# A change to a kernel

A Trainium2 kernel in raw Bass. Each change is traced through the code before it is run; then its result is given, and at the end why.

## The inputs

The reference program's inputs, by name, type and shape:

~~~text
L0_attn_x: float32 [4, 1024, 256]
L0_attn_w_qkv: float32 [768, 256]
L0_attn_w_out: float32 [256, 256]
L0_ffn_wqkv: float32 [2, 256, 1536]
L0_ffn_q_scale: float32 [2, 64]
L0_ffn_k_scale: float32 [2, 64]
L0_ffn_wo: float32 [2, 512, 256]
L0_ffn_ln_g: float32 [2, 256]
L0_ffn_ln_b: float32 [2, 256]
L0_ffn_w1: float32 [2, 256, 1364]
L0_ffn_b1: float32 [2, 1364]
L0_ffn_w2: float32 [2, 682, 256]
L0_ffn_b2: float32 [2, 256]
~~~

## The kernel

This version passes the check below. Parts that the changes do not touch are left out, as marked.

~~~python
from contextlib import ExitStack
import numpy as np
import concourse.bass as bass
from concourse import mybir
F32 = mybir.dt.float32
F32R = mybir.dt.float32r
ALU = mybir.AluOpType
ACT = mybir.ActivationFunctionType
AX_X = mybir.AxisListType.X
P = 128
B, L, D = 4, 1024, 256
KD = D // P
TILES = L // P
G_HEADS, G_DIM = 16, 16
UNITS = B * G_HEADS // 2
CH = 512
EPS = 1e-5
STORES = 2 * KD + KD
def flat(ap):
    return ap.rearrange("o p n -> (o p) n")
def apart(eng, passed):
    eng.sem_inc(passed, 1)
def prepare_tokens(nc, wt, x, wqkv_t, rope, ident_in, xnt, qs_dram, ks_dram, v_dram, stored):
    with ExitStack() as ctx:
        sb = lambda n, s, d=F32: ctx.enter_context(nc.sbuf_tensor(n, s, d))
        ps = lambda n, s: ctx.enter_context(nc.psum_tensor(n, s, F32))
# ... lines 27 to 32 stand in the diff
        moments = sb("moments", [P, 2, 4, 2])
# ... lines 34 to 40 stand in the diff
        split = sb("split", [P, 2, 4, 2, CH], F32R)
        v_sb = sb("v_sb", [P, 2, 4, D])
        ps_x = [ps(f"ps_x{k}", [P, CH]) for k in range(KD)]
        ps_qk = [ps(f"ps_qk{k}", [P, CH]) for k in range(2)]
        ps_v = [ps(f"ps_v{k}", [P, CH]) for k in range(2)]
        ps_t = [ps(f"ps_t{k}", [P, CH]) for k in range(2)]
        dve_passed, pool_passed = sem("a_dve_passed"), sem("a_pool_passed")
        consts_in = sem("consts_in")
        x_loaded = [sem(f"x_loaded{c}") for c in range(2)]
        half_set = sem("half_set")
        stats_done = sem("stats_done")
        moments_done = sem("moments_done")
        eps_added = sem("eps_added")
# ... lines 54 to 61 stand in the diff
        rope_cos = sem("rope_cos")
        rope_sin = sem("rope_sin")
        rope_sum = sem("rope_sum")
# ... lines 65 to 70 stand in the diff
                def load(i, c):
                    src = x[bass.ds(i, 1), c * CH:(c + 1) * CH, :].rearrange("o (t p) n -> p (o t) n", p=P)
                    sp.dma_start(x_in[:, c, :, :], src).then_inc(x_loaded[c], 16)
                def store(i, c):
                    sp.wait_ge(low_done, 8 * i + 4 * c + 4)
                    for part, dram in ((0, qs_dram), (1, ks_dram)):
                        for f in range(KD):
                            dst = dram[bass.ds(2 * i + f, 1), :, :, :, c * CH:(c + 1) * CH].rearrange("o h d s n -> (o h d) s n")
                            sp.dma_start(dst, split[:, c, 2 * part + f, :, :].bitcast(F32)).then_inc(stored[c], 16)
                    sp.wait_ge(v_copied, 8 * i + 4 * c + 4)
                    for f in range(KD):
                        dst = v_dram[bass.ds(2 * i + f, 1), c * 4:c * 4 + 4, :, :].rearrange("o t p n -> p (o t) n")
                        sp.dma_start(dst, v_sb[:, c, :, f * P:(f + 1) * P]).then_inc(stored[c], 16)
                load(0, 0)
                sp.dma_start(ident[:, :], ident_in).then_inc(consts_in, 16)
                sp.dma_start(wqkv[:, :, :], wqkv_t.rearrange("(k p) n -> p k n", p=P)).then_inc(consts_in, 16)
                sp.dma_start(table[:, :, :, :], rope.rearrange("(t p) s n -> p t s n", p=P)).then_inc(consts_in, 16)
                load(0, 1)
                def load_next(i):
                    for c in range(2):
                        sp.wait_ge(xn_done, 8 * i + 4 * c + 4)
                        load(i + 1, c)
                load_next(0)
                with sp.Fori(0, B - 2) as i:
                    store(i, 0)
                    load_next(i + 1)
                    store(i, 1)
                for i in (B - 2, B - 1):
                    for c in range(2):
                        store(i, c)
            @block.gpsimd
            def _(pool):
                nc.gpsimd.memset(half[:, :], -0.5).then_inc(half_set, 1)
                nc.gpsimd.memset(xnt[:, :, :, 0:1], 0.0).then_inc(half_set, 1)
                pool.wait_ge(half_set, 2)
                def inverse_deviation(i, c):
                    pool.wait_ge(moments_done, 8 * i + 4 * c + 4)
                    apart(pool, pool_passed)
                    nc.gpsimd.tensor_scalar(rstd[:, c, :], moments[:, c, :, 1], EPS, None, ALU.add).then_inc(eps_added, 1)
                    pool.wait_ge(eps_added, 2 * i + c + 1)
# ... lines 111 to 124 stand in the diff
                                pool.wait_ge(qk_turned, 8 * i + t - 1)
                            elif not isinstance(i, int) or i:
                                pool.wait_ge(qk_turned, 8 * i + t - 1)
                            nc.gpsimd.tensor_tensor(qkr[:, t % 2, :], roped[:, t % 2, :], turned[:, t % 2, :],
                                                    ALU.add).then_inc(rope_sum, 1)
                            if not last and t in (1, 4):
                                inverse_deviation(i + 1, t // 4)
                inverse_deviation(0, 0)
                inverse_deviation(0, 1)
                if wt:
                    pool.wait_ge(rstd_done, 2)
                    wt.clear(nc)
                body(0, False)
                with pool.Fori(1, B - 1) as i:
                    body(i, False)
                body(B - 1, True)
            @block.vector
            def _(dve):
                def normalise(i, c):
                    dve.wait_ge(x_loaded[c], 16 * i + 16)
                    for t in range(4):
                        nc.vector.bn_stats(stats[:, c, t, :], x_in[:, c, t, :]).then_inc(stats_done, 1)
                    dve.wait_ge(stats_done, 8 * i + 4 * c + 4)
                    apart(dve, dve_passed)
                    for t in range(4):
                        nc.vector.bn_aggr(moments[:, c, t, :], stats[:, c, t, :]).then_inc(moments_done, 1)
                def scale(i, c, before):
                    dve.wait_ge(rstd_done, 2 * i + c + 1)
                    if before:
                        dve.wait_ge(x_turned, 4 * i + 2 * c - 2)
                    for t in range(4):
                        nc.vector.tensor_scalar(xn[:, c, t, :], x_in[:, c, t, :], moments[:, c, t, 0:1],
                                                rstd[:, c, t:t + 1], ALU.subtract, ALU.mult).then_inc(xn_done, 1)
                def rotate(i, t, first):
                    dve.wait_ge(qk_mm, 8 * i + t + 1)
                    if t >= 2 or not first:
                        dve.wait_ge(rope_sum, 8 * i + t - 1)
                    src = ps_qk[t % 2][:, :].rearrange("p (h n) -> p h n", n=G_DIM)
                    cos = table[:, t, 0, :].rearrange("p (o n) -> p o n", o=1).broadcast_to([P, 2 * G_HEADS, G_DIM])
                    sin = table[:, t, 1, :].rearrange("p (o n) -> p o n", o=1)
                    a = roped[:, t % 2, :].rearrange("p (h n) -> p h n", n=G_DIM)
                    r = turned[:, t % 2, :].rearrange("p (h n) -> p h n", n=G_DIM)
                    hd = G_DIM // 2
                    nc.vector.tensor_tensor(a, src, cos, ALU.mult)
                    nc.vector.tensor_tensor(r[:, :, 0:hd], src[:, :, hd:], sin[:, :, 0:hd].broadcast_to([P, 2 * G_HEADS, hd]), ALU.mult)
                    nc.vector.tensor_tensor(r[:, :, hd:], src[:, :, 0:hd], sin[:, :, hd:].broadcast_to([P, 2 * G_HEADS, hd]),
                                            ALU.mult).then_inc(rope_sin, 1)
                def low(i, t):
                    dve.wait_ge(high_done, 8 * i + t + 1)
# ... lines 174 to 181 stand in the diff
                        elif not first:
                            low(i - 1, TILES - 1)
                        if not last and t in (1, 4):
                            normalise(i + 1, t // 4)
                        if not last and t in (3, 6):
                            scale(i + 1, t // 4, True)
                    if last:
                        low(i, TILES - 1)
                normalise(0, 0)
                normalise(0, 1)
# ... lines 192 to 197 stand in the diff
                body(B - 1, False, True)
            @block.scalar
# ... lines 200 to 210 stand in the diff
                    for t in range(TILES):
                        c = t // 4
                        if t % 4 == 0 and not first:
                            act.wait_ge(stored[c], 16 * STORES * i)
                        act.wait_ge(v_mm, 8 * i + t + 1)
# ... lines 216 to 226 stand in the diff
                body(B - 1, False, True)
            @block.tensor
            def _(pe):
                def turn_x(i, c, first):
# ... lines 231 to 236 stand in the diff
                        mm.then_inc(x_turned, 1)
                def project(i, t, first):
                    c, s = t // 4, slice((t % 4) * P, (t % 4 + 1) * P)
                    if t % 4 == 0:
                        pe.wait_ge(xs_done, 4 * i + 2 * c + 2)
# ... lines 242 to 252 stand in the diff
                    if t >= 2 or not first:
                        pe.wait_ge(low_done, 8 * i + t - 1)
                    for f in range(4):
                        mm = nc.tensor.transpose(ps_t[t % 2][:, f * P:(f + 1) * P], qkr[:, t % 2, f * P:(f + 1) * P], ident[:, :])
                    mm.then_inc(qk_turned, 1)
                def body(i, first, last):
                    if first:
                        turn_x(i, 0, True)
                    for t in range(TILES):
# ... lines 262 to 268 stand in the diff
                        elif not first:
                            turn_qk(i - 1, TILES - 1, False)
# ... lines 271 to 276 stand in the diff
                body(B - 1, False, True)
def global_attention(nc, wt, ident_in, qs_dram, ks_dram, v_dram, stored, o_dram, o_stored):
    with ExitStack() as ctx:
        sb = lambda n, s, d=F32: ctx.enter_context(nc.sbuf_tensor(n, s, d))
        ps = lambda n, s: ctx.enter_context(nc.psum_tensor(n, s, F32))
        sem = lambda n: ctx.enter_context(nc.semaphore(n))
        NB = 4
        BLOCK, PAIRS, TERMS, ROWS = 4 * G_DIM, 2 * G_DIM, 3 * G_DIM, 3 * G_DIM + 2
        ident = sb("g_ident", [P, P])
        q_st, k_st = zip(*[[sb(f"{n}_st{u}", [2 * BLOCK, L], F32R) for n in "qk"] for u in range(NB)])
        maxima = sb("maxima", [P, 2, 2, TILES, 2])
        row_max = sb("row_max", [P, 2, TILES])
        zeros = sb("zeros", [P, 2, TILES])
        max_hl = sb("max_hl", [P, 2, 2, TILES], F32R)
        max_rows = sb("max_rows", [4 * TILES, P])
        v_st = sb("v_st", [P, TILES, 2 * NB, 2 * G_DIM])
        v_in = sb("v_in", [P, TILES, P])
        probs = sb("probs", [P, 4, 2, L])
        o_sb = sb("o_sb", [P, 2, CH])
        ps_st = [ps(f"ps_st{j}", [P, L]) for j in range(2)]
        ps_m = [ps(f"ps_m{k}", [P, CH]) for k in range(3)]
        ps_o = ps("ps_o", [P, CH])
        pool_passed = sem("g_pool_passed")
        ident_loaded = sem("g_ident_loaded")
        v_ones = sem("v_ones")
        k_ones = sem("k_ones")
        qk_in = [sem(f"qk_in{u}") for u in range(NB)]
        v_loaded = sem("v_loaded")
        v_placed = sem("v_placed")
        m_ready = sem("m_ready")
        m_used = sem("m_used")
        max_found = sem("max_found")
        max_high = sem("max_high")
        split_done = sem("split_done")
        rows_in = [sem(f"rows_in{u}") for u in range(NB)]
        st_ready = sem("st_ready")
        exp_done = sem("exp_done")
        pv_done = sem("pv_done")
        o_copied = sem("o_copied")
        HALF = 2 * TILES
        TURN = 6
        TURNED = HALF + 4 * (TURN - 4)
        USES = 2 * HALF + 1
        LEAD = USES + HALF
        M_BANKS = 3
        ITERS = UNITS // NB
        LOADS = 16 * 8
        def products(n, kt):
            return 2 * (TILES * n + kt + 1)
        def side(e):
            return 1 - e // 2 % 2
        def rows(j, n):
            return slice(BLOCK * j, BLOCK * j + n)
        def bank(base, use):
            return ps_m[((base if isinstance(base, int) else LEAD) + use) % M_BANKS]
        def turned_at(n):
            if isinstance(n, int) and n == 0:
                return 2 * HALF
            return LEAD + USES * (n - 1) + (HALF if isinstance(n, int) and n == UNITS - 1 else TURNED)
        with nc.Block() as block:
            @block.sync
            def _(sp):
                def load(i, u, first=False):
                    for j in range(2):
                        head, at = 2 * u + j, BLOCK * j
                        src = qs_dram[bass.ds(i, 1), head, :, :, :].rearrange("o d s n -> (o d s) n")
                        sp.dma_start(q_st[u][at:at + PAIRS, :].bitcast(F32), src).then_inc(qk_in[u], 16)
                        src = ks_dram[bass.ds(i, 1), head, :, 0, :].rearrange("o d n -> (o d) n")
                        sp.dma_start(k_st[u][at:at + PAIRS, :].bitcast(F32),
                                     src.unsqueeze(1).broadcast_to([G_DIM, 2, L])).then_inc(qk_in[u], 16)
                        if first:
                            sp.wait_ge(k_ones, 2 * u + j + 1)
                        for dst, dram, s in ((q_st, qs_dram, 0), (k_st, ks_dram, 1)):
                            src = dram[bass.ds(i, 1), head, :, s, :].rearrange("o d n -> (o d) n")
                            sp.dma_start(dst[u][at + PAIRS:at + TERMS, :].bitcast(F32), src).then_inc(qk_in[u], 16)
                def load_v(i):
                    sp.dma_start(v_in[:, :, :], v_dram[bass.ds(i, 1), :, :, :].rearrange("o t p n -> p (o t) n")).then_inc(v_loaded, 16)
                def place_rows(i, u):
                    sp.wait_ge(m_used, turned_at(NB * i + u) + 1)
                    for j in range(2):
                        sp.dma_start(q_st[u][BLOCK * j + TERMS:BLOCK * j + ROWS, :].bitcast(F32),
                                     max_rows[j * 2 * TILES:(j + 1) * 2 * TILES, :]).then_inc(rows_in[u], 16)
                def store_o(i, u):
                    sp.wait_ge(o_copied, NB * i + u + 1)
                    dst = o_dram[bass.ds(NB * i + u, 1), :, :].rearrange("o p n -> (o p) n")
                    sp.dma_start(dst, o_sb[:, u % 2, :]).then_inc(o_stored[u % 2], 16)
                def body(i, first, last):
                    for u in range(NB):
# ... lines 365 to 370 left out
                        elif not last:
                            place_rows(i + 1, 0)
                        if not last:
# ... lines 374 to 378 left out
                    if last:
# ... lines 380 to 403 left out
            def _(pool):
                for cols in (slice(0, 1), slice(1 + G_DIM, 2 * G_DIM)):
                    nc.gpsimd.memset(v_st[:, :, :, cols], 1.0).then_inc(v_ones, 1)
                def place_v(i, kt):
                    pool.wait_ge(v_loaded, 16 * i + 16)
                    apart(pool, pool_passed)
                    nc.gpsimd.tensor_copy(v_st[:, kt, :, 1:1 + G_DIM], v_in[:, kt, :].rearrange("p (e n) -> p e n", n=G_DIM)).then_inc(v_placed, 1)
                def split_maxima(n):
# ... lines 412 to 416 left out
                    nc.gpsimd.tensor_tensor(max_hl[:, :, 1, :], row_max[:, :, :], max_hl[:, :, 0, :], ALU.subtract).then_inc(split_done, 1)
                def body(i, last):
                    for u in range(NB):
                        n = NB * i + u
                        if not last or u + 1 < NB:
                            pool.wait_ge(v_placed, TILES * (i + 1))
                            split_maxima(n + 1)
                        if not last:
# ... lines 425 to 441 left out
            def _(pe):
# ... lines 443 to 464 left out
                def scores(n, kt, u, j, h):
# ... lines 466 to 469 left out
                    mm = nc.tensor.matmul(ps_st[j][:, h * CH:(h + 1) * CH], k_st[u][r, kt * P:(kt + 1) * P],
                                          q_st[u][r, h * CH:(h + 1) * CH], start=True, stop=True)
                    if h == 1:
                        mm.then_inc(st_ready, 1)
                def product(n, kt, i, u, part):
# ... lines 475 to 480 left out
                    for j in range(2):
                        for h in range(2):
                            r = 32 * (2 * j + h)
                            mm = nc.tensor.matmul(ps_o[r:r + 32, q], v_st[:, kt, 2 * u + j, :],
                                                  probs[:, kt % 4, j, h * CH + q.start:h * CH + q.stop], start=(kt == 0 and part == 0), stop=(kt == TILES - 1 and part == 1))
                    mm.then_inc(pv_done, 1)
# ... lines 487 to 502 left out
                def body(i, first, last):
                    for u in range(NB):
# ... lines 505 to 508 left out
                        more1, more2 = not last or u + 1 < NB, not last or u + 2 < NB
# ... lines 510 to 530 left out
                        if last and u == NB - 1:
# ... lines 532 to 544 left out
            def _(dve):
# ... lines 546 to 562 left out
                def body(i, last):
                    for u in range(NB):
                        n = NB * i + u
                        base = LEAD + USES * n
                        more1, more2 = not last or u + 1 < NB, not last or u + 2 < NB
# ... lines 568 to 591 left out
            def _(act):
                def copy_o(n, i, u):
# ... lines 594 to 596 left out
                    nc.scalar.copy(o_sb[:, u % 2, :], ps_o[:, :]).then_inc(o_copied, 1)
                def body(i, first, last):
# ... lines 599 to 612 left out
                    if last:
# ... lines 614 to 621 left out
HEADS, HDIM = 8, 64
INNER = HEADS * HDIM
HID = int(D * 4 * 2 / 3)
CHUNKS = B * L // CH
# ... lines 626 to 634 left out
class Weights:
    def __init__(self, ctx, nc, wqkv, wo, ln_g, ln_b, w1, b1, w2, b2, mask_in, ident_in):
        sb = lambda n, s, d=F32: ctx.enter_context(nc.sbuf_tensor(n, s, d))
        per = lambda n, s: [sb(f"{n}{l}", s) for l in range(DEPTH)]
        sem = lambda n: ctx.enter_context(nc.semaphore(n))
        self.dram = dict(wqkv=wqkv, wo=wo, ln_g=ln_g, ln_b=ln_b, w1=w1, b1=b1, w2=w2, b2=b2, mask=mask_in, ident=ident_in)
        self.wqkv = [sb(f"wqkv_{n}", [P, KD, 3 * INNER], F32R) for n in ("high", "low")]
        self.w1 = [sb(f"w1_{n}", [P, KD, (2 * FT + 1) * P], F32R) for n in ("high", "low")]
        self.wo = sb("wo_l", [P, INNER // P, D])
        self.w2 = sb("w2_l", [P, FT + 1, D])
# ... lines 645 to 653 left out
        self.wqkv_dram = nc.dram_tensor("wqkv_raw", (DEPTH, D, 3 * INNER), F32, kind="Internal").ap()
        self.w1_dram = nc.dram_tensor("w1_raw", (DEPTH, D, 2 * HID), F32, kind="Internal").ap()
# ... lines 656 to 664 left out
    def clear(self, nc):
        nc.gpsimd.memset(self.w1[1][:, :, 2 * FT * P:].bitcast(F32), 0.0).then_inc(self.set, 1)
# ... lines 667 to 669 left out
        nc.gpsimd.memset(self.mean_w[:, :], 1.0 / D).then_inc(self.set, 1)
        nc.gpsimd.memset(self.parity[:, 0:1], 0.0)
        nc.gpsimd.memset(self.parity[:, 1:2], 1.0).then_inc(self.set, 1)
    def copy_raw(self, sp):
        sp.dma_start(self.wqkv_dram, self.dram["wqkv"]).then_inc(self.raw, 16)
        sp.dma_start(self.w1_dram, self.dram["w1"]).then_inc(self.raw, 16)
    def load_wqkv(self, sp, l):
        sp.dma_start(self.wqkv[1][:, :, :].bitcast(F32), self.wqkv_dram[l].rearrange("(k p) n -> p k n", p=P)).then_inc(self.wqkv_in, 16)
    def load_wo(self, sp, l):
        sp.dma_start(self.wo[:, :, :], self.dram["wo"][l].rearrange("(k p) n -> p k n", p=P)).then_inc(self.wo_in, 16)
    def load_w1(self, sp, l):
        for k in range(KD):
            rows = self.w1_dram[l, k * P:(k + 1) * P, :]
            dst = self.w1[1][:, k, :].bitcast(F32)
# ... lines 684 to 689 left out
    def early_x(self, c):
        if c < 2:
            return self.tables[0].rearrange("p (e a) b n -> p e (a b n)", e=2)[:, c, :].rearrange("p (t n) -> p t n", n=D)
        if c < 4:
            return self.tables[1].rearrange("p (e a) b n -> p e (a b n)", e=2)[:, c - 2, :].rearrange("p (t n) -> p t n", n=D)
        return self.rope[c - 4].rearrange("p k n -> p (k n)").rearrange("p (t n) -> p t n", n=D)
    def load_x(self, sp, x, x_in):
        for c in range(EARLY):
            src = x[c // 2, c % 2 * CH:(c % 2 + 1) * CH, :].rearrange("(t p) n -> p t n", p=P)
            sp.dma_start(self.early_x(c), src).then_inc(x_in, 16)
    def early_s(self, c):
        return self.wqkv[c // 3][:, :, c % 3 * CH:(c % 3 + 1) * CH].bitcast(F32)
# ... lines 702 to 704 left out
    def split_part(self, nc, pool, part):
        k, (w, loaded, count, high, low) = part % 2, ((self.wqkv, self.wqkv_in, 16, self.wqkv_high, self.wqkv_low),
                                                     (self.w1, self.w1_in, self.W1_LOADS, self.w1_high, self.w1_low))[part // 2]
# ... lines 708 to 710 left out
        nc.gpsimd.tensor_tensor(w[1][:, k, :], w[1][:, k, :].bitcast(F32), w[0][:, k, :], ALU.subtract).then_inc(low, 1)
        pool.wait_ge(low, k + 1)
    def load_small(self, nc, sp):
        get = lambda dst, src: sp.dma_start(dst, src).then_inc(self.small_in, 16)
# ... lines 715 to 727 left out
def local_layers(nc, wt, xpos, q_scale, k_scale, xnt, w_out_t, o_dram, o_stored, inv_dram, s_dram, s_stored, x, x_early):
    with ExitStack() as ctx:
        sb = lambda n, s, d=F32: ctx.enter_context(nc.sbuf_tensor(n, s, d))
        ps = lambda n: ctx.enter_context(nc.psum_tensor(n, [P, CH], F32))
        sem = lambda n: ctx.enter_context(nc.semaphore(n))
# ... lines 733 to 756 left out
        ps_q, ps_k, ps_v, ps_o = ps("ps_q"), ps("ps_k"), ps("ps_v"), ps("l_ps_o")
        ring = [ps(f"ring{b}") for b in range(2)]
        ffn = [ps(f"ffn{b}") for b in range(2)]
        dve_passed, pool_passed = sem("l_dve_passed"), sem("l_pool_passed")
# ... lines 761 to 806 left out
        PT, TQ, TK, SC = 0, 4, 5, 6
# ... lines 808 to 814 left out
        PLAN = ((0, 0, None, ("wqkv", 0)), (1, 0, None, None), (2, 0, 0, ("w1", 0)), ((3, CHUNKS), 0, 0, None),
                ((CHUNKS, CHUNKS + 2), 1, 0, ("wqkv", 1)), (CHUNKS + 2, 1, 1, ("w1", 1)), ((CHUNKS + 3, LAST), 1, 1, None),
                (LAST, None, 1, None), (LAST + 1, None, 1, None))
        def run(eng, body, prepare=None):
            for g, la, lf, weights in PLAN:
                if weights and weights[0] == "wqkv" and prepare:
                    prepare(*weights)
                if isinstance(g, int):
                    first = (lambda: prepare(*weights)) if weights and weights[0] == "w1" and prepare else None
# ... lines 824 to 836 left out
        with nc.Block() as block:
            @block.gpsimd
            def _(pool):
# ... lines 840 to 846 left out
                def body(g, la, lf, before_hidden=None):
                    for w in range(WPC):
# ... lines 849 to 852 left out
                        apart(pool, pool_passed)
# ... lines 854 to 868 left out
            def _(pe):
                def project(g, w, kinds):
# ... lines 871 to 873 left out
                    for n in kinds:
                        bank, done, free = ((ps_q, q_mm, roped), (ps_k, k_mm, roped), (ps_v, v_mm, v_out))[n]
                        if not isinstance(g, int) or W:
                            pe.wait_ge(free, W)
                        for e, (k, a, b) in enumerate(THREE):
                            mm = nc.tensor.matmul(bank[:, :], h[a][:, k, w * P:(w + 1) * P], wt.wqkv[b][:, k, n * INNER:(n + 1) * INNER],
                                                  start=(e == 0), stop=(e == len(THREE) - 1))
                        mm.then_inc(done, 1)
# ... lines 882 to 884 left out
                def turn_probs(W, p):
                    pe.wait_ge(p_ready, 4 * (W - 2) + p + 1)
                    ring_wait(W, PT + p)
                    for j in range(2):
                        for s in range(2):
                            mm = nc.tensor.transpose(ring[(PT + p) % 2][:, (2 * j + s) * P:(2 * j + s + 1) * P],
                                                     probs[:, 2 * p + j, s * P:(s + 1) * P], wt.ident[:, :])
                    mm.then_inc(ring_ready[(PT + p) % 2], 1)
                def values(W, w, p):
# ... lines 894 to 897 left out
                    for s, slot in enumerate(((ws - 1) % WPC, ws)):
                        for j in range(2):
                            head = 2 * p + j
                            mm = nc.tensor.matmul(ps_o[j * HDIM:(j + 1) * HDIM, p * P:(p + 1) * P],
                                                  v_ring[:, slot, head * HDIM:(head + 1) * HDIM], p_turned[:, p % 2, j, s, :],
                                                  start=(s == 0), stop=(s == 1))
                    if p == HEADS // 2 - 1:
                        mm.then_inc(pv_mm, 1)
                def turn_qk(W, s):
# ... lines 907 to 909 left out
                    for p in range(HEADS // 2):
                        mm = nc.tensor.transpose(ring[r % 2][:, p * P:(p + 1) * P], qk_n[:, s, p * P:(p + 1) * P], wt.ident[:, :])
                    mm.then_inc(ring_ready[r % 2], 1)
                def scores(W, w, half):
# ... lines 914 to 919 left out
                    for e in range(2):
                        p = 2 * half + e
                        for j in range(2):
                            head = slice(j * HDIM, (j + 1) * HDIM)
                            out = ring[j][:, 2 * e * P:(2 * e + 2) * P]
                            if ws:
                                mm = nc.tensor.matmul(out, q_t[head, p, :], k_ring[head, p, (ws - 1) * P:(ws + 1) * P], start=True, stop=True)
                            else:
                                nc.tensor.matmul(out[:, 0:P], q_t[head, p, :], k_ring[head, p, (WPC - 1) * P:], start=True, stop=True)
                                mm = nc.tensor.matmul(out[:, P:], q_t[head, p, :], k_ring[head, p, 0:P], start=True, stop=True)
                            if e:
                                mm.then_inc(ring_ready[j], 1)
                def ffn_fill(g, bank, use, operands, before_last=None):
                    if not isinstance(g, int) or (g - 2) * USES[bank] + use > 0:
                        pe.wait_ge(ffn_taken[bank], (g - 2) * USES[bank] + use)
                    for n, (a, b) in enumerate(operands):
                        if before_last and n == len(operands) - 1:
                            before_last()
                        mm = nc.tensor.matmul(ffn[bank][:, :], a, b, start=(n == 0), stop=(n == len(operands) - 1))
                    mm.then_inc(ffn_ready[bank], 1)
                def output_product(g, lf):
                    pe.wait_ge(o_out, WPC * (g - 1))
                    for m in range(KD):
                        ffn_fill(g, m, WO, [(wt.wo[:, p, m * P:(m + 1) * P], o_ring[:, bass.ds(g % 2, 1), p, :].rearrange("p o n -> p (o n)"))
                                            for p in range(HEADS // 2)])
                def shifted(src):
                    return src[:, 0, 1:], src[:, 1, 0:CH]
# ... lines 947 to 953 left out
                def hidden_tile(g, lf, f):
                    if f == 0:
                        pe.wait_ge(normed, KD * (g - 1))
                    for bank in range(2):
                        c = (bank * FT + f) * P
                        ffn_fill(g, bank, GATE + f, [(wt.w1[a][:, k, c:c + P], (f_high, f_low)[b][:, k, :]) for k, a, b in THREE])
                def tails(g, lf):
                    ffn_fill(g, 0, TAILS, [(wt.w1[a][:, k, 2 * FT * P:], (f_high, f_low)[b][:, k, :]) for k, a, b in THREE])
# ... lines 962 to 965 left out
                def project_o(c):
# ... lines 967 to 969 left out
                    for m in range(KD):
                        if c:
                            pe.wait_ge(s_copied, KD * (c - 1) + m + 1)
                        for f in range(KD):
                            mm = nc.tensor.matmul(ffn[m][:, :], w_out[:, f * D + m * P:f * D + (m + 1) * P], o_n[:, f, :], start=(f == 0), stop=(f == KD - 1))
                        mm.then_inc(s_ready, 1)
# ... lines 976 to 1047 left out
                def prepare(name, l):
                    if name == "wqkv":
# ... lines 1050 to 1056 left out
            def _(sp):
# ... lines 1058 to 1062 left out
                for s, scale in enumerate((q_scale, k_scale)):
# ... lines 1064 to 1072 left out
                for c in range(CHUNKS):
                    if c:
                        sp.wait_ge(divided, c)
                    for f in range(KD):
                        src = o_dram.rearrange("(i u) (j h r) n -> i h (u j) r n", u=4, j=2, h=2)[2 * (c // 2) + f, c % 2]
                        sp.dma_start(o_raw[:, f, :], src[:, 1:1 + G_DIM, :]).then_inc(o_in, 16)
                        src = inv_dram.rearrange("(i u) (j h) n -> i h (u j) n", u=4, j=2)[2 * (c // 2) + f, c % 2]
                        sp.dma_start(o_inv[:, f, :], src.unsqueeze(1).broadcast_to([8, G_DIM, CH])).then_inc(o_in, 16)
# ... lines 1081 to 1099 left out
            def _(act):
                def head_squares(W):
                    for s, (bank, mm) in enumerate(((ps_q, q_mm), (ps_k, k_mm))):
                        act.wait_ge(mm, W + 1)
# ... lines 1104 to 1106 left out
                def take_v(W, w):
                    act.wait_ge(v_mm, W + 1)
                    nc.scalar.copy(v_ring[:, w, :], ps_v[:, :]).then_inc(v_out, 1)
                def take_probs(W, p):
                    r = PT + p
                    act.wait_ge(ring_ready[r % 2], ring_use(W, r) + 1)
                    nc.scalar.copy(p_turned[:, p % 2, :, :, :].rearrange("p j s n -> p (j s n)"), ring[r % 2][:, :]).then_inc(ring_taken[r % 2], 1)
                def take_o(g, w):
                    act.wait_ge(pv_mm, WPC * g + w - 1)
                    chunk, ws = (g, w - 2) if w >= 2 else (g - 1, w + 2)
                    nc.scalar.copy(o_ring[:, bass.ds(chunk % 2, 1), :, ws * P:(ws + 1) * P].rearrange("p o h n -> p (o h) n"),
                                   ps_o[:, :].rearrange("p (h n) -> p h n", n=P)).then_inc(o_out, 1)
                def take_qk(W, w):
                    ws = (w - 1) % WPC
                    act.wait_ge(ring_ready[TQ % 2], ring_use(W, TQ) + 1)
                    nc.scalar.copy(q_t[:, :, :].rearrange("p h n -> p (h n)"), ring[TQ % 2][:, :]).then_inc(ring_taken[TQ % 2], 1)
                    act.wait_ge(ring_ready[TK % 2], ring_use(W, TK) + 1)
                    nc.scalar.copy(k_ring[:, :, ws * P:(ws + 1) * P], ring[TK % 2][:, :].rearrange("p (h n) -> p h n", n=P)).then_inc(ring_taken[TK % 2], 1)
# ... lines 1125 to 1132 left out
                def take_s(c):
                    if c:
                        act.wait_ge(s_stored, 16 * c)
                    for m in range(KD):
                        act.wait_ge(s_ready, KD * c + m + 1)
                        nc.scalar.copy(s_sb[:, m, :], ffn[m][:, :]).then_inc(s_copied, 1)
# ... lines 1139 to 1208 left out
                def prepare(name, l):
                    if l == 0:
                        return
                    w, loaded, count, done = ((wt.wqkv, wt.wqkv_in, 16, wt.wqkv_high) if name == "wqkv" else
                                              (wt.w1, wt.w1_in, wt.W1_LOADS, wt.w1_high))
                    act.wait_ge(loaded, count * (l + 1))
                    for k in range(KD):
                        nc.scalar.copy(w[0][:, k, :], w[1][:, k, :].bitcast(F32)).then_inc(done, 1)
# ... lines 1217 to 1221 left out
            def _(dve):
                def take_h(g, n):
                    if not isinstance(g, int) or g:
                        dve.wait_ge(v_mm, WPC * g)
                    src = lambda k, s: xnt[:, k, bass.ds(n, 1), s].rearrange("p o n -> p (o n)")
                    cols = (slice(1, 1 + CH), slice(0, CH))
                    for k in range(KD):
                        nc.vector.tensor_copy(h[0][:, k, :], src(k, cols[k])).then_inc(h_high, 1)
                    for k in range(KD):
                        dve.wait_ge(h_high, KD * g + k + 1)
                        nc.vector.tensor_tensor(h[1][:, k, :], src(k, cols[k]), h[0][:, k, :], ALU.subtract).then_inc(h_ready, 1)
                def rotate(g, w, la):
                    W = WPC * g + w
                    tab = tables[la][:, bass.ds((g % 2) * WPC + w, 1), :, :].rearrange("p o s n -> p (o s) n")
# ... lines 1236 to 1238 left out
                    for s, bank in enumerate((ps_q, ps_k)):
# ... lines 1240 to 1246 left out
                    for s, bank in enumerate((ps_q, ps_k)):
# ... lines 1248 to 1259 left out
                def mask_and_max(g, w, half):
# ... lines 1261 to 1266 left out
                    for n in range(4 * half, 4 * half + 4):
                        head, r = scored(n), SC + n // 2
                        if n % 2 == 0:
                            dve.wait_ge(ring_ready[r % 2], ring_use(W, r) + 1)
                            apart(dve, dve_passed)
                        src = ring[r % 2][:, (n % 2) * 2 * P:(n % 2 + 1) * 2 * P]
                        ins = nc.vector.tensor_tensor_reduce(pair(probs[:, head, :]), pair(src), mask, -1.0, 3.4e38, ALU.add, ALU.min, neg_max[:, head:head + 1])
# ... lines 1274 to 1285 left out
                def x_chunk(n, k, s):
                    return xnt[:, k, bass.ds(n, 1), s].rearrange("p o n -> p (o n)")
                def add_attention(g, n):
                    nc.vector.tensor_scalar(mid[:, :, 0:1], mid[:, :, CH:CH + 1], wt.parity[:, bass.ds(g % 2, 1)], None, ALU.mult).then_inc(carried, 1)
# ... lines 1290 to 1304 left out
                def shift(g, lf):
# ... lines 1306 to 1312 left out
                    for k in range(KD):
                        dve.wait_ge(f_high_done, 2 * (g - 2) + k + 1)
                        nc.vector.tensor_tensor(f_low[:, k, :], centred[:, k, :], f_high[:, k, :], ALU.subtract).then_inc(normed, 1)
# ... lines 1316 to 1328 left out
                def carry(g, n):
                    for m in range(KD):
                        dve.wait_ge(ffn_taken[1 - m], (g - 2) * USES[1 - m] + W2 + m + 1)
                    nc.vector.tensor_scalar(xnt[:, :, bass.ds((n + 1) % CHUNKS, 1), 0:1].rearrange("p k o n -> p k (o n)"),
                                            xnt[:, :, bass.ds(n, 1), CH:CH + 1].rearrange("p k o n -> p k (o n)"),
                                            wt.parity[:, bass.ds((g + 1) % 2, 1)], None, ALU.mult).then_inc(x_out, 1)
                def body(g, la, lf, before_hidden=None):
                    n = g - 2 - CHUNKS * lf if lf is not None else None
                    for w in range(WPC):
# ... lines 1338 to 1340 left out
                        if w == 0 and (not isinstance(g, int) or g < LAST):
                            nc.vector.tensor_copy(wt.mask[:, 2:3, :], wt.mask[:, bass.ds(g % 2, 1), :]).then_inc(mask_picked, 1)
# ... lines 1343 to 1387 left out
                def prepare(name, l):
                    if l == 0:
                        scale_tables(0 if name == "wqkv" else 1)
                        return
                    w, high, done = (wt.wqkv, wt.wqkv_high, wt.wqkv_low) if name == "wqkv" else (wt.w1, wt.w1_high, wt.w1_low)
                    for k in range(KD):
                        dve.wait_ge(high, KD * l + k + 1)
                        nc.vector.tensor_tensor(w[1][:, k, :], w[1][:, k, :].bitcast(F32), w[0][:, k, :], ALU.subtract).then_inc(done, 1)
# ... lines 1396 to 1410 left out
def combine(nc, wt, x, x_early, xnt, s_dram, s_stored, out):
    with ExitStack() as ctx:
        sb = lambda n, s: ctx.enter_context(nc.sbuf_tensor(n, s, F32))
        sem = lambda n: ctx.enter_context(nc.semaphore(n))
        s_late = sb("s_late", [P, CHUNKS - EARLY, KD, CH])
        x_late = sb("x_late", [P, CHUNKS - EARLY, 4, D])
        silu = sb("silu", [P, 2, KD, CH])
        gated = sb("gated", [P, 2, KD, CH])
        result = sb("result", [P, 2, 4, D])
        ps_t = [[ctx.enter_context(nc.psum_tensor(f"ps_t{c}{m}", [P, CH], F32)) for m in range(2)] for c in range(2)]
# ... lines 1421 to 1433 left out
        with nc.Block() as block:
            @block.sync
            def _(sp):
                for n in range(EARLY, CHUNKS):
                    sp.dma_start(s_late[:, n - EARLY, :, :], s_dram[n]).then_inc(s_late_in, 16)
                for n in range(EARLY, CHUNKS):
                    src = x[n // 2, n % 2 * CH:(n % 2 + 1) * CH, :].rearrange("(t p) n -> p t n", p=P)
                    sp.dma_start(x_late[:, n - EARLY, :, :], src).then_inc(x_late_in, 16)
# ... lines 1442 to 1448 left out
            def _(act):
                for n in range(CHUNKS):
                    for k in range(KD):
                        if n >= 2:
                            act.wait_ge(gated_done[k], n - 1)
                        nc.scalar.activation(silu[:, n % 2, k, :], xnt[:, k, n, 1:], ACT.Silu).then_inc(silu_done[k], 1)
# ... lines 1455 to 1489 left out
            def _(pe):
                for n in range(CHUNKS):
# ... lines 1492 to 1495 left out
                    for m in range(2):
                        for t in range(2):
                            for k in range(KD):
                                q = slice((2 * m + t) * P, (2 * m + t + 1) * P)
                                mm = nc.tensor.transpose(ps_t[n % 2][m][:, t * D + k * P:t * D + (k + 1) * P], gated[:, n % 2, k, q], wt.ident[:, :])
                        mm.then_inc(turned_back, 1)
# ... lines 1502 to 1524 left out
def gated_attention_kernel(nc, x, w_qkv_t, w_out_t, wqkv, q_scale, k_scale, wo, ln_g, ln_b, w1, b1, w2, b2,
                           rope, xpos, masks, ident, spread, out):
    with ExitStack() as ctx:
        internal = lambda n, s: nc.dram_tensor(n, s, F32, kind="Internal").ap()
        xnt = ctx.enter_context(nc.sbuf_tensor("xnt", [P, KD, CHUNKS, 1 + CH], F32))
# ... lines 1530 to 1538 left out
        with ExitStack() as layers:
            wt = Weights(layers, nc, wqkv, wo, ln_g, ln_b, w1, b1, w2, b2, masks, ident)
            prepare_tokens(nc, wt, x, w_qkv_t, rope, ident, xnt, qs_dram, ks_dram, v_dram, stored)
            global_attention(nc, wt, ident, qs_dram, ks_dram, v_dram, stored, o_dram, o_stored)
            local_layers(nc, wt, xpos, q_scale, k_scale, xnt, w_out_t, o_dram, o_stored, inv_dram, s_dram, s_stored, x, x_early)
            combine(nc, wt, x, x_early, xnt, s_dram, s_stored, out)
# ... lines 1545 to 1548 left out
def kernel(**inputs):
# ... lines 1550 to 1561 left out
    for i, (shape, dtype) in enumerate(_OUTS):
# ... lines 1563 to 1568 left out
~~~

## The check

Each version is built for the chip and then run in the instruction-level simulator with its race detector on. The run must end, and the outputs must be finite and agree with the reference within bounds. A version can fail by a data race, a semaphore race, a deadlock, NaN or inf, wrong values, a read of memory that it has not written, or a refusal by the build. The simulator fills memory that was never written with NaN and refuses most reads of bytes that still belong to an earlier tile.

## Change 1, to the kernel above

~~~diff
--- before.py
+++ after.py
@@ -27,6 +27,7 @@
         sem = lambda n: ctx.enter_context(nc.semaphore(n))
         ident = sb("a_ident", [P, P])
         wqkv = sb("a_wqkv", [P, KD, 3 * D])
+        w_parts = [w[:, :, 0:3 * D] for w in wt.wqkv]
         table = sb("a_rope", [P, TILES, 2, G_DIM])
         x_in = sb("x_in", [P, 2, 4, D])
         stats = sb("stats", [P, 2, 4, 6])
@@ -34,7 +35,7 @@
         half = sb("half", [P, 4])
         rstd = sb("rstd", [P, 2, 4])
         xn = sb("xn", [P, 2, 4, D])
-        xs = sb("xs", [P, 2, KD, CH])
+        xs = [sb("xs_high", [P, 2, KD, CH], F32R), wt.w1[0][:, :, 0:2 * CH].rearrange("p k (c n) -> p c k n", c=2)]
         roped = sb("roped", [P, 2, 2 * D])
         turned = sb("turned", [P, 2, 2 * D])
         qkr = sb("qkr", [P, 2, 2 * D])
@@ -54,8 +55,11 @@
         rstd_done = sem("rstd_done")
         xn_done = sem("xn_done")
         x_turned = sem("x_turned")
+        w_high, w_low = sem("a_w_high"), sem("a_w_low")
+        xs_high = sem("xs_high")
         xs_done = sem("xs_done")
         xnt_done = sem("xnt_done")
+        edge_done = sem("edge_done")
         qk_mm = sem("qk_mm")
         v_mm = sem("v_mm")
         v_copied = sem("v_copied")
@@ -65,6 +69,7 @@
         qk_turned = sem("qk_turned")
         high_done = sem("high_done")
         low_done = sem("low_done")
+        TERMS3 = [(k, a, b) for k in range(KD) for a, b in ((0, 0), (0, 1), (1, 0))]
         with nc.Block() as block:
             @block.sync
             def _(sp):
@@ -111,14 +116,11 @@
                     nc.gpsimd.tensor_tensor(rstd[:, c, :], rstd[:, c, :], half[:, :], ALU.pow).then_inc(rstd_done, 1)
                 def body(i, last):
                     for c in range(2):
-                        pool.wait_ge(xs_done, 4 * i + 2 * c + 2)
-                        apart(pool, pool_passed)
-                        for k in range(KD):
-                            nc.gpsimd.tensor_copy(xnt[:, k, bass.ds(2 * i + c, 1), 1:].rearrange("p o n -> p (o n)"),
-                                                  xs[:, c, k, :]).then_inc(xnt_done, 1)
                         if c == 0:
+                            pool.wait_ge(xnt_done, 4 * i + 2)
+                            apart(pool, pool_passed)
                             nc.gpsimd.tensor_copy(xnt[:, :, bass.ds(2 * i + 1, 1), 0:1].rearrange("p k o n -> p k (o n)"),
-                                                  xs[:, 0, :, CH - 1:]).then_inc(xnt_done, 1)
+                                                  xnt[:, :, bass.ds(2 * i, 1), CH:].rearrange("p k o n -> p k (o n)")).then_inc(edge_done, 1)
                         for t in range(4 * c, 4 * c + 4):
                             pool.wait_ge(rope_sin, 8 * i + t + 1)
                             if t >= 2:
@@ -174,8 +176,18 @@
                     c, s = t // 4, slice((t % 4) * P, (t % 4 + 1) * P)
                     nc.vector.tensor_tensor(split[:, c, :, 1, s], ps_t[t % 2][:, :].rearrange("p (f n) -> p f n", f=4),
                                             split[:, c, :, 0, s], ALU.subtract).then_inc(low_done, 1)
+                def x_low(i, c):
+                    for k in range(KD):
+                        dve.wait_ge(xs_high, 4 * i + 2 * c + k + 1)
+                        nc.vector.tensor_tensor(xs[1][:, c, k, :], ps_x[k][:, :], xs[0][:, c, k, :], ALU.subtract).then_inc(xs_done, 1)
                 def body(i, first, last):
+                    if first:
+                        x_low(i, 0)
                     for t in range(TILES):
+                        if t == 3:
+                            x_low(i, 1)
+                        if t == TILES - 1 and not last:
+                            x_low(i + 1, 0)
                         rotate(i, t, first)
                         if t:
                             low(i, t - 1)
@@ -192,6 +204,9 @@
                 scale(0, 0, False)
                 scale(0, 1, False)
                 dve.wait_ge(consts_in, 48)
+                for k in range(KD):
+                    dve.wait_ge(w_high, k + 1)
+                    nc.vector.tensor_tensor(w_parts[1][:, k, :], wqkv[:, k, :], w_parts[0][:, k, :], ALU.subtract).then_inc(w_low, 1)
                 body(0, True, False)
                 with dve.Fori(1, B - 1) as i:
                     body(i, False, False)
@@ -200,11 +215,12 @@
             def _(act):
                 def take_x(i, c, first):
                     if not first:
-                        act.wait_ge(xnt_done, 5 * i + 2 * c - 2)
                         act.wait_ge(v_mm, 8 * i + 4 * c - 4)
                     act.wait_ge(x_turned, 2 * (2 * i + c) + 2)
                     for k in range(KD):
-                        nc.scalar.copy(xs[:, c, k, :], ps_x[k][:, :]).then_inc(xs_done, 1)
+                        nc.scalar.copy(xs[0][:, c, k, :], ps_x[k][:, :]).then_inc(xs_high, 1)
+                    for k in range(KD):
+                        nc.scalar.copy(xnt[:, k, bass.ds(2 * i + c, 1), 1:].rearrange("p o n -> p (o n)"), ps_x[k][:, :]).then_inc(xnt_done, 1)
                 def body(i, first, last):
                     if first:
                         take_x(i, 0, True)
@@ -216,11 +232,14 @@
                         nc.scalar.copy(v_sb[:, c, t % 4, :], ps_v[t % 2][:, 0:D]).then_inc(v_copied, 1)
                         if t == 2:
                             take_x(i, 1, first)
-                        if t == TILES - 1 and not last:
+                        if t == TILES - 2 and not last:
                             take_x(i + 1, 0, False)
                         act.wait_ge(qk_turned, 8 * i + t + 1)
                         nc.scalar.copy(split[:, c, :, 0, (t % 4) * P:(t % 4 + 1) * P],
                                        ps_t[t % 2][:, :].rearrange("p (f n) -> p f n", f=4)).then_inc(high_done, 1)
+                act.wait_ge(consts_in, 48)
+                for k in range(KD):
+                    nc.scalar.copy(w_parts[0][:, k, :], wqkv[:, k, :]).then_inc(w_high, 1)
                 body(0, True, False)
                 with act.Fori(1, B - 1) as i:
                     body(i, False, False)
@@ -231,6 +250,7 @@
                     pe.wait_ge(xn_done, 8 * i + 4 * c + 4)
                     if c or not first:
                         pe.wait_ge(xs_done, 4 * i + 2 * c)
+                        pe.wait_ge(xnt_done, 4 * i + 2 * c)
                     for k in range(KD):
                         for t in range(4):
                             mm = nc.tensor.transpose(ps_x[k][:, t * P:(t + 1) * P], xn[:, c, t, k * P:(k + 1) * P], ident[:, :])
@@ -242,11 +262,11 @@
                     if t >= 2 or not first:
                         pe.wait_ge(rope_sin, 8 * i + t - 1)
                         pe.wait_ge(v_copied, 8 * i + t - 1)
-                    for k in range(KD):
-                        mm = nc.tensor.matmul(ps_qk[t % 2][:, :], xs[:, c, k, s], wqkv[:, k, 0:2 * D], start=(k == 0), stop=(k == KD - 1))
+                    for n, (k, a, b) in enumerate(TERMS3):
+                        mm = nc.tensor.matmul(ps_qk[t % 2][:, :], xs[a][:, c, k, s], w_parts[b][:, k, 0:2 * D], start=(n == 0), stop=(n == len(TERMS3) - 1))
                     mm.then_inc(qk_mm, 1)
-                    for k in range(KD):
-                        mm = nc.tensor.matmul(ps_v[t % 2][:, 0:D], xs[:, c, k, s], wqkv[:, k, 2 * D:], start=(k == 0), stop=(k == KD - 1))
+                    for n, (k, a, b) in enumerate(TERMS3):
+                        mm = nc.tensor.matmul(ps_v[t % 2][:, 0:D], xs[a][:, c, k, s], w_parts[b][:, k, 2 * D:], start=(n == 0), stop=(n == len(TERMS3) - 1))
                     mm.then_inc(v_mm, 1)
                 def turn_qk(i, t, first):
                     pe.wait_ge(rope_sum, 8 * i + t + 1)
@@ -262,7 +282,7 @@
                         project(i, t, first)
                         if t == 2:
                             turn_x(i, 1, first)
-                        if t == TILES - 1 and not last:
+                        if t == TILES - 2 and not last:
                             turn_x(i + 1, 0, False)
                         if t:
                             turn_qk(i, t - 1, first)
@@ -271,6 +291,7 @@
                     if last:
                         turn_qk(i, TILES - 1, False)
                 pe.wait_ge(consts_in, 48)
+                pe.wait_ge(w_low, KD)
                 body(0, True, False)
                 with pe.Fori(1, B - 1) as i:
                     body(i, False, False)
~~~

### Trace

1. The diff, in order.
- `w_parts` aliases columns 0:768 of both `wt.wqkv` tensors.
- `xs` becomes a list: new F32R `xs_high`, plus a view of `wt.w1[0]` columns 0:1024.
- New semaphores: `w_high`, `w_low`, `xs_high`, `edge_done`. `TERMS3` has six terms.
- Pool drops the xs-to-xnt copies and keeps the edge copy, now from `xnt`.
- DVE gains `x_low` (reads `ps_x[k]`, increments `xs_done`) and the low part of the weights.
- ACT `take_x` copies `ps_x[k]` to `xs[0]`, then again to `xnt`. It also makes the high weights, and its next-image call moves to t=6.
- PE `turn_x` also waits on `xnt_done`, its next-image call moves to t=6, matmuls use six terms, and it waits for `w_low`.

2. Shapes and space. HID is int(682.67)=682. The definition of FT is left out; `wt.clear` treats columns from 2*FT*P as the tail, and five full tiles of 682 put that at 1280, above 1024. The view "p k (c n) -> p c k n" gives [P, 2, 2, 512], the shape of `xs[0]`. The old `xs` had the same size as `xs_high`, so SBUF does not grow. Both matmul operands are F32R and are written through F32R outputs.

3. Do others write the borrowed bytes in this block? The printed sync stream loads only x, ident, `wqkv` and the table. `wt.clear` touches the tail of `w1[1]`; its lines 667 to 669 are left out. No printed line conflicts.

4. Weights. ACT waits `consts_in` 48 and increments `w_high` to 1 and 2. DVE waits k+1 and increments `w_low`. PE waits `w_low` at KD=2. Every part is written before the first matmul, and the chain orders PE after ACT through DVE.

5. Does the first image get stuck? PE `turn_x(0,0)` needs xn_done 4 and raises x_turned to 2. ACT raises xs_high to 2, then xnt_done to 2. DVE `x_low(0,0)` raises xs_done to 2, and `project(0,0)` waits for 2. At PE t=2, `turn_x(0,1)` needs xs_done 2 and xnt_done 2, both present. ACT reaches its t=2 after qk_turned 2, which PE issues after `turn_x(0,1)`, and then makes xs_high 4. DVE at t=3 waits for 3 and 4, which need nothing later from DVE. It closes.

6. Does a middle image get stuck, i=1? PE t=6 runs `turn_x(2,0)`, needing xn_done 20 (DVE `scale(2,0)` at t=3), xs_done 8 (DVE `x_low(1,1)` at t=3) and xnt_done 8. ACT t=5 waits qk_turned 14, issued at PE t=6 after that turn, from rotate of tile 5. ACT t=6 then takes chunk (2,0). DVE at t=7 waits xs_high 9 and 10. ACT does not need rotate of tile 7 for these. The last image skips the next take on all three engines. No cycle.

7. Reuse of `xs`. ACT waits `v_mm` at `8 * i + 4 * c - 4`. For (2,0) this is 12, so tiles 0 to 3 of image 1 are finished with slot 0 of both parts. For (1,1) it is 8, all of image 0. DVE writes `xs[1]` only after `xs_high`, so the same wait covers it. The removed `xnt_done` wait protected the pool's reads of `xs`, which are gone.

8. The edge. Pool waits `xnt_done` at `4 * i + 2`, which is both copies of chunk 2i, and reads column 512, formerly xs column 511. It writes column 0 of chunk 2i+1, while ACT writes columns 1 on. The initial memset is held by half_set 2. For i=3 the count is 14, reached by `take_x(3,0)`. Values and order are right.

9. Reuse of `ps_x`. `turn_x` for chunk number m waits both counts at 2m, so PE never writes over DVE or ACT reads. This protects PE against both readers, but says nothing about the readers against each other.

10. Are the two readers of `ps_x` apart? ACT issues, with no wait between them, `nc.scalar.copy(xs[0][:, c, k, :], ps_x[k][:, :])` for k=0, 1 and then the xnt copy `ps_x[k][:, :]` for k=0, 1. DVE waits only `xs_high` at 4i+2c+k+1 and then reads `ps_x[k][:, :]`. DVE's read of bank 0 may start once ACT's first copy ends. ACT's third copy reads bank 0 again and waits for nothing from DVE. Neither read is ordered with the other.

11. Is the overlap real? The Trainium skill's VectorE page gives a PSUM-to-SBUF cost of about 120+FD cycles on VectorE and 172+FD on ScalarE. With 512 elements that is roughly 658 ns and 570 ns. From the end of ACT's first copy, DVE holds bank 0 from 0 to about 658, and ACT's xnt copy of bank 0 begins at about 570. For k=1 DVE runs about 658 to 1316 and ACT about 1140 to 1710. Both banks meet, already at chunk (0,0), where DVE stands waiting for xs_high.

12. Is a read against a read harmless? The skill's PSUM page says it is not: a ScalarE read with a VectorE read on one bank and quadrant raises PSUM_COLLISION, and colliding readers mostly get wrong data. Both reads here cover all 128 partitions. The neighbouring code keeps such pairs apart: `low` waits `high_done` before reading `ps_t`, and ACT does not read that tile of `ps_t` again.

13. Weighing. Waits, counts, aliases and values close. The one unclosed place is the double reading of `ps_x` by ACT and DVE, which overlaps from the first chunk. Whether the detector counts two reads of a bank as a conflict is the remaining doubt; if it does not, the version should pass. The forecast is a PSUM bank conflict between the xnt copy and `x_low`.

Verdict before the run: it fails with a data race (chance of passing: 42 in 100).

### Result

The version failed with a data race.

~~~text
PsumBankConflict: PSUM bank conflict (core 0): DVE READ(ps_x0) and the earlier Activation READ(ps_x0) both use PSUM bank 0, partitions 0-31, and nothing orders them: the earlier instruction is Activation instruction #5 and engine DVE is only synchronized with Activation instructions through #3.
Prior Instruction I-735 : ACT TensorCopy out=[dt.float32@xnt_set+1:[[8208, 128], [1, 512]]] in=[dt.float32@ps_x0_set:[[512, 128], [1, 512]]]  update:S[xnt_done]++1
Current Instruction I-405 : DVE TensorTensor wait:S[xs_high]>=1 out=[dt.float32r@w1_high_set:[[2816, 128], [1, 512]]] in=[dt.float32@ps_x0_set:[[512, 128], [1, 512]], dt.float32r@xs_high_set:[[2048, 128], [1, 512]]] op=AluOpType.subtract  update:S[xs_done]++1
~~~

## Trying a fix

Step 10 found this fault. Activation instruction #5 is the xnt copy of `ps_x[0]`; the DVE read is `x_low`, whose `xs_high` wait covers Activation only through #3. ACT can wait for `xs_done` for each k; copying `xnt` from the rounded `xs[0]` instead would lose the low part.

~~~diff
--- before.py
+++ after.py
@@ -221,4 +221,5 @@
                         nc.scalar.copy(xs[0][:, c, k, :], ps_x[k][:, :]).then_inc(xs_high, 1)
                     for k in range(KD):
+                        act.wait_ge(xs_done, 4 * i + 2 * c + k + 1)
                         nc.scalar.copy(xnt[:, k, bass.ds(2 * i + c, 1), 1:].rearrange("p o n -> p (o n)"), ps_x[k][:, :]).then_inc(xnt_done, 1)
                 def body(i, first, last):
~~~

Each bank is now read by ACT, then DVE, then ACT, with a count between. The new risk is a cycle: ACT at t=2 waits for DVE's start of t=3, and at t=6 for its start of t=7. DVE needs only `high_done` of tiles 1 and 5 before those points, which ACT has already issued. For chunk (0,0), `x_low` comes before any rotate. A hidden fault in left-out lines remains possible, but a pass is likely. Chance of passing: 88 in 100.

The patched version passed the check.

The run confirms that the one wait clears the reported conflict and closes no cycle in the simulator; the patched version was not run on a chip. It cures the fault by ordering the two readers of each bank. It also holds ACT's xnt copies, and the instructions behind them, until DVE has reached `x_low`; the two engines may still read different banks at once. The forecast's "DVE needs only `high_done`" is false: `rotate` also waits for `qk_mm` and `rope_sum`. `x_low` could instead subtract from `xnt` in SBUF, with its waits reordered.

## Why change 1 failed

The deciding rule is the Trainium skill's PSUM page: two engines on one bank and quadrant at once collide, a read against a read included.

Before the change ACT alone read `ps_x`; Pool took `xnt` from `xs` in SBUF.

On a chip the result could be wrong: where the two reads meet, that page reports status 1004 and mostly wrong data. How often they would meet was not run.

The trace in hindsight. The forecast was right, by the right cause, which step 10 decided. Step 11's figures recount: 632/0.96 is about 658 ns and 684/1.2 is 570 ns, so by that estimate bank 0 overlaps from 570 to 658 and bank 1 from 1140 to 1316; no run timed it. The result settles step 13's doubt: the detector does count two reads of a bank. The patched version passed, which bears out step 13 that nothing else the check tests was open. Steps 2 and 3 rested partly on left-out lines: FT was inferred as 5, which the message's row of 2816 = 2 × 11 × 128 elements for `w1_high_set` supports, while lines 667 to 669 stay unseen.

To carry over. When a change makes a second engine access a PSUM bank on a 32-partition quadrant that another engine also accesses, check that every access there by the first engine, including any issued after the signalling increment, is ordered with the second engine's; two reads at the same time collide too.
